# A change to a kernel

A Trainium2 kernel in Tile. Each change is traced through the code before it is run; then its result is given, and at the end why.

## The inputs

The reference program's inputs, by name, type and shape:

~~~text
x: float32 [2, 1024, 256]
ctx_768: float32 [2, 77, 192]
L0_attn_Wq: float32 [256, 256]
L0_attn_Wk: float32 [256, 256]
L0_attn_Wv: float32 [256, 256]
L0_attn_Wo: float32 [256, 256]
L0_attn_last_k_init: float32 [63, 16, 16]
L0_attn_last_v_init: float32 [63, 16, 16]
L0_xattn_w_q: float32 [256, 1024]
L0_xattn_w_k: float32 [192, 1024]
L0_xattn_w_v: float32 [192, 1024]
L0_xattn_w_out: float32 [1024, 256]
L0_xattn_b_out: float32 [256]
L0_ffn_shared_w1: float32 [256, 1024]
L0_ffn_shared_b1: float32 [1024]
L0_ffn_shared_w2: float32 [1024, 256]
L0_ffn_shared_b2: float32 [256]
L0_ffn_router_w: float32 [256, 8]
L0_ffn_router_b: float32 [8]
L0_ffn_exp_w1: float32 [8, 256, 1024]
L0_ffn_exp_b1: float32 [8, 1024]
L0_ffn_exp_w2: float32 [8, 1024, 256]
L0_ffn_exp_b2: float32 [8, 256]
~~~

## The kernel

This version passes the check below. Parts that the changes do not touch are left out, as marked.

~~~python
import heapq
from contextlib import ExitStack
import einops
import numpy as np
import concourse.bass as bass
import concourse.tile as tile
from concourse import mybir
from concourse._compat import with_exitstack
F32 = mybir.dt.float32
F16 = mybir.dt.float16
BF16 = mybir.dt.bfloat16
I32 = mybir.dt.int32
AF = mybir.ActivationFunctionType
ALU = mybir.AluOpType
AX = mybir.AxisListType
PSUM = bass.MemoryType.PSUM
DRAM = bass.MemoryType.DRAM
ET = mybir.EngineType
B = 2
L = 1024
D = 256
T = B * L
H = 16
DH = 16
NP = H // 2
U = 8
UB = U // B
TU = T // U
TT = TU // 128
XH = 16
XD = 64
NC_ = 77
CD = 192
NR = XH * NC_
NCHK = (NR + 127) // 128
FF = 1024
NE = 8
NT = T // 128
NSLOT = (2 * T + NE * 127) // 128
EPS = 1e-5
S_X = 256.0
S_W = 64.0
S_Q = 16.0
S_P = 1024.0
S_O = 16.0
S_A = 64.0
S_XP = 4096.0
S_G = 16.0
PSTAGS = {"a": 3, "b": 2, "c": 3}
class _Val:
    def __init__(self):
        self.v = None
class _Root:
    def __init__(self, plan, name, shape, dtype, pool=None, tag=None, bufs=1, ap=None):
        self.plan, self.name, self.shape, self.dtype = plan, name, list(shape), dtype
        self.pool, self.tag, self.bufs, self.ap = pool, tag or name, bufs, ap
        self.writes, self.reads, self.base, self.ops = [], [], [], []
    def real(self):
        if self.ap is None:
            self.ap = self.pool.p.tile(self.shape, self.dtype, tag=self.tag, name=self.name, bufs=self.bufs)
        return self.ap
class _Lazy:
    def __init__(self, root, shape, chain=()):
        self.root, self.shape, self.chain = root, tuple(shape), chain
    @property
    def dtype(self):
        return self.root.dtype
    def _new(self, shape, step):
        return _Lazy(self.root, shape, self.chain + (step,))
# ... lines 70 to 83 left out
    def rearrange(self, pat, **kw):
        d = np.broadcast_to(np.int8(0), self.shape)
        return self._new(einops.rearrange(d, pat, **kw).shape, ("rearrange", pat, kw))
    def unsqueeze(self, ax):
        s = list(self.shape)
        s.insert(ax, 1)
        return self._new(s, ("unsqueeze", ax))
    def to_broadcast(self, shape):
        return self._new(shape, ("to_broadcast", shape))
    def bitcast(self, dt):
        return self._new(self.shape, ("bitcast", dt))
    def real(self):
        a = self.root.real()
        for st in self.chain:
            if st[0] == "get":
                a = a[tuple(bass.ds(x.v, 1) if isinstance(x, _Val) else x for x in st[1])]
            elif st[0] == "rearrange":
                a = a.rearrange(st[1], **st[2])
            else:
                a = getattr(a, st[0])(*st[1:])
        return a
class _Off:
    def __init__(self, ap):
        self.ap = ap
def _free(a):
    n = 1
    for s in a.shape[1:]:
        n *= s
    return n
def _real(a):
    if isinstance(a, _Lazy):
        return a.real()
    if isinstance(a, _Off):
        return bass.IndirectOffsetOnAxis(ap=a.ap.real(), axis=0)
    return a
class _Op:
    __slots__ = ("i", "eng", "cost", "lat", "deps", "roots", "calls", "prio", "func", "succ", "ndep", "start", "end", "stage", "meth")
    def __init__(self, i, eng):
        self.i, self.eng, self.cost, self.lat = i, eng, 0.0, 0.0
        self.deps, self.roots, self.calls = set(), [], []
        self.func, self.succ, self.ndep, self.start, self.end = None, [], 0, 0.0, 0.0
        self.stage, self.meth = None, None
class _Eng:
    def __init__(self, plan, name):
        self._p, self._n = plan, name
    def __getattr__(self, m):
        def call(*a, **k):
            return self._p.record(self._n, m, a, k)
        return call
class _Pool:
    def __init__(self, plan, op=None):
        self.plan, self.p, self.op, self.roots, self.n = plan, None, op, [], 0
    def tile(self, shape, dtype, name, tag=None, bufs=1):
        r = _Root(self.plan, name, shape, dtype, self, tag, BUFS.get(tag, bufs))
        self.roots.append(r)
        return _Lazy(r, shape)
_TABLE = {AF.Exp: 0, AF.Gelu: 1}
def _lat(a, b):
    if a == b:
        return 0.9 if a == "SP" else 0.06
    return {("ACT", "PE"): 0.31, ("PE", "ACT"): 0.27, ("ACT", "DVE"): 0.15, ("POOL", "ACT"): 0.07}.get((a, b), 0.2)
class _Plan:
    def __init__(self, tc):
        self.tc, self.nc = tc, tc.nc
        self.ops, self.group_, self.pool_ops = [], None, []
        self.stage, self.span_ = None, None
    def pool(self, name, **kw):
        cm = ExitStack()
        p = _Pool(self)
        def enter():
            p.p = cm.enter_context(self.tc.tile_pool(name=name, bufs=1, **kw))
        p.op = self._boundary(enter, ())
        p.close = lambda: self._boundary(cm.close, p.roots)
        return p
    def _boundary(self, fn, roots):
        o = self._op("NONE")
        if self.pool_ops:
            o.deps.add(self.pool_ops[-1].i)
        for r in roots:
            o.deps.update(r.ops)
        o.calls.append(fn)
        self.pool_ops.append(o)
        return o
    def span(self, stage, t0, t1):
        if self.span_:
            i0, a, b = self.span_
            n = len(self.ops) - i0
            for j in range(n):
                self.ops[i0 + j].prio = a + (b - a) * j / n
        self.stage, self.span_ = stage, (len(self.ops), t0, t1)
    def _op(self, eng):
        o = _Op(len(self.ops), eng)
        o.prio = 0.0
        self.ops.append(o)
        return o
    def external(self, ap, name):
        return _Lazy(_Root(self, name, ap.shape, ap.dtype, ap=ap), ap.shape)
    def group(self):
        return _Group(self)
    def _access(self, o, reads, writes):
# ... lines 184 to 193 left out
        for r in writes:
            if r.reads:
                r.base = r.reads + r.writes
                r.writes, r.reads = [], []
            o.deps.update(r.base)
            if o.i not in r.writes[-1:]:
                r.writes.append(o.i)
        o.deps.discard(o.i)
    def record(self, eng, m, a, k):
        ins, outs = [], []
        if m == "value_load":
            outs_, ins_ = [], [a[1]]
        else:
            outs_ = [k["out"]] if "out" in k else [a[0]]
            if k.get("accum_out") is not None:
                outs_.append(k["accum_out"])
            rest = list(a) if "out" in k else list(a[1:])
            rest += [v for n, v in k.items() if n not in ("out", "accum_out")]
            ins_ = [x.ap if isinstance(x, _Off) else x for x in rest]
            if m == "matmul" and k.get("start") is False:
                ins_.append(outs_[0])
# ... lines 215 to 217 left out
        lo = [x for x in outs_ if isinstance(x, _Lazy)]
        o = self.group_ if self.group_ is not None else self._op(eng)
        if o.eng is None:
            o.eng = eng
# ... lines 222 to 225 left out
        o.stage, o.meth = self.stage, m
        self._cost(o, eng, m, a, k, outs_[0] if outs_ else None, [x for x in ins_ if isinstance(x, (_Lazy, bass.AP))])
        nc = self.nc
        e = {"PE": nc.tensor, "ACT": nc.scalar, "DVE": nc.vector, "POOL": nc.gpsimd, "SP": nc.sync}[eng]
        if m == "value_load":
            val, src, kw = a[0], a[1], k
            def go():
                val.v = nc.values_load(src.real(), **kw)
        else:
            def go():
                after = k.get("after")
                kk = {n: _real(v) for n, v in k.items() if n != "after"}
                r = getattr(e, m)(*[_real(v) for v in a], **kk)
                if after is not None:
                    after(r)
                return r
        o.calls.append(go)
        return o
    def _cost(self, o, eng, m, a, k, out, ins):
        n = _free(out) if out is not None else 0
        ps = any(isinstance(x, _Lazy) and x.root.pool is not None and x.root.tag in PSTAGS for x in ins)
        if m == "value_load":
            o.cost += 0.1
        elif eng == "PE":
            if m == "transpose":
                c = TRC
            else:
                f32 = k["lhsT"].dtype == F32
                c = (max(n, 128) / 2.4 * 4 if f32 else max(n, 56) / 2.4) / 1000 + 0.003
            o.cost += c
        elif eng == "ACT":
            c = ((50 if ps else 92) + 0.833 * n) / 1000
            if isinstance(k.get("bias"), _Lazy):
                c += 0.093
# ... lines 260 to 275 left out
        elif m == "dma_start":
            o.cost += 0.5
            nb = 1
            for s in out.shape:
                nb *= s
            o.lat += 2.4 + nb * (2 if out.dtype in (F16, BF16) else 4) / 250e3
        else:
            if m == "tensor_reduce":
                n = _free(ins[0])
            o.cost += (180 + (1.0 if m in ("memset", "iota") else 2.2) * n) / 1000
    def schedule(self):
        ops = self.ops
# ... lines 288 to 296 left out
        order, t = [], 0.0
        free = {e: 0.0 for e in ("PE", "ACT", "DVE", "POOL", "SP", "NONE")}
        ready = {e: [] for e in free}
        pend, done = [], []
# ... lines 301 to 305 left out
        def fits(o):
            for r in o.roots:
                if r.pool is not None and r not in placed:
                    key = (r.pool, r.tag)
                    need = sum(1 for q in o.roots if q.pool is r.pool and q.tag == r.tag and q not in placed)
                    if live.get(key, 0) + need > r.bufs:
                        return False
            return True
        while n < len(ops):
            progress = True
            while progress:
                progress = False
                for e in free:
# ... lines 319 to 321 left out
                    while ready[e]:
                        pr, i = heapq.heappop(ready[e])
                        o = ops[i]
                        if fits(o) and not (o.func == 1 and self.exp_left):
                            pick = o
                            break
                        skipped.append((pr, i))
                        if len(skipped) > 400:
                            break
# ... lines 331 to 334 left out
                    o = pick
                    progress = True
                    n += 1
                    c = o.cost
# ... lines 339 to 353 left out
                    for q in o.succ:
                        lat = 0.0 if e == "NONE" else o.lat + _lat(e, ops[q].eng)
                        heapq.heappush(pend, (t + c + lat, q))
            if n >= len(ops):
                break
            cand = [x for x in (done[0][0] if done else None, pend[0][0] if pend else None) if x is not None]
            cand += [f for e, f in free.items() if f > t + 1e-9 and ready[e]]
            if not cand:
# ... lines 362 to 380 left out
    def issue(self):
        self.span(None, 0, 0)
        self.exp_left = sum(1 for o in self.ops if o.func == 0)
        for o in self.schedule():
            for c in o.calls:
                c()
class _Group:
    def __init__(self, plan):
        self.plan = plan
    def __enter__(self):
        self.plan.group_ = self.plan._op(None)
        return self.plan.group_
    def __exit__(self, *a):
        self.plan.group_ = None
        return False
PER = 30
SPANS = {"init": (0, 20), "qkv": (-30, 0), "prep": (10, 80), "sload": (150, 200), "self": (30, 60), "cross": (80, 110),
         "norm": (108, 115), "route": (320, 330), "shared": (320, 400), "moe": (400, 630)}
TRC = 0.056
BUFS = {}
@with_exitstack
def tile_decoder_layer(ctx: ExitStack, tc: tile.TileContext, x, wqT, wkT, wvT, woP, kin, vin, ctxT,
# ... lines 403 to 405 left out
    V, A, G, PE, SP = (_Eng(pl, n) for n in ("DVE", "ACT", "POOL", "PE", "SP"))
    ld = SP.dma_start
    out = pl.external(out, "out")
    dram = pl.pool("dram", space=DRAM)
    ps = pl.pool("ps", space=PSUM)
    cp = pl.pool("cp")
    def bank(name, tag):
        return ps.tile([128, 512], F32, tag=tag, name=name, bufs=PSTAGS[tag])
    def split(hi, lo, src, scale):
        A.activation(hi, src, AF.Copy, scale=scale)
        V.scalar_tensor_tensor(lo, src, scale, hi, ALU.mult, ALU.subtract)
    def span(name, u=0):
        t0, t1 = SPANS[name]
        pl.span(f"{name}{u}", t0 + PER * u, t1 + PER * u)
    span("init")
    PASS = ((0, 0), (0, 1), (1, 0))
    def mm3(p, lhsT, rhs, n, before=(), deps=()):
        with pl.group() as o:
            o.deps.update(d.i for d in deps)
            for r in before:
                o.deps.update(r.root.reads or r.root.base)
            i = 0
            for k in range(n):
                for a, b in PASS:
                    PE.matmul(p, lhsT=lhsT(k, a), rhs=rhs(k, b), start=(i == 0), stop=(i == 3 * n - 1))
                    i += 1
    ident = cp.tile([128, 128], F32, name="ident")
    G.memset(ident, 0.0)
    G.affine_select(ident, ident, [[-1, 128]], ALU.not_equal, 1.0, base=0, channel_multiplier=1)
    identb = cp.tile([128, 128], BF16, name="identb")
    V.tensor_copy(identb, ident)
    mhalf = cp.tile([128, 16], F32, name="mhalf")
    G.memset(mhalf, -0.5)
    lg = cp.tile([128, NT, NE], F32, name="lg")
    x2d = [dram.tile([128, TT, D], F32, name=f"x2d{u}") for u in range(U)]
    x3td = [dram.tile([128, 2, 2, TU], F16, name=f"x3td{u}") for u in range(U)]
    xnd = dram.tile([T + 128, D], F32, name="xnd")
    info = dram.tile([128 * NSLOT, 2], F32, name="info")
    sp = pl.pool("sp", side="right")
    s1 = sp.tile([128, 2, 2, FF], F16, name="s1")
    s2 = sp.tile([128, 2, 8, D], F16, name="s2")
    sb1 = sp.tile([128, 8], F32, name="sb1")
    sb2b = sp.tile([128, D], F32, name="sb2b")
    def load_split(src, hi, lo, name, shape):
        st = sp.tile(shape, F32, tag="wst", name=name, bufs=4)
        ld(out=st, in_=src)
        split(hi, lo, st, S_W)
    def load_ffn(w1, w2, hi1, lo1, hi2, lo2, name):
        for k in range(2):
            for n in range(2):
                ns = slice(n * 512, (n + 1) * 512)
                load_split(w1[k * 128:(k + 1) * 128, ns], hi1[:, k, ns], lo1[:, k, ns], f"{name}1{k}{n}", [128, 512])
        for q in range(4):
            load_split(w2[q * 256:(q + 1) * 256, :].rearrange("(f p) d -> p f d", p=128),
                       hi2[:, q * 2:q * 2 + 2, :], lo2[:, q * 2:q * 2 + 2, :], f"{name}2{q}", [128, 2, D])
    wp = pl.pool("wp")
    pa = pl.pool("pa")
    pb = pl.pool("pb")
    pr = pl.pool("pr", side="right")
    xu = {}
    def load_x(u):
        xu[u] = []
        for t in range(TT):
            xt = pa.tile([128, D], F32, tag="x", name=f"x{u}_{t}", bufs=8)
            r = u * TU + t * 128
            ld(out=xt, in_=x[r:r + 128, :])
            xu[u].append(xt)
    load_x(0)
    wq_s, wk_s, wv_s, wo_s = [
        (wp.tile([128, 2, D], F16, name=n + "h"), wp.tile([128, 2, D], F16, name=n + "l"))
        for n in ("wq", "wk", "wv", "wo")
    ]
    for i, (w, (hi, lo)) in enumerate(((wkT, wk_s), (wqT, wq_s), (wvT, wv_s))):
        st = pr.tile([128, 2, D], F32, tag="wst0", name=f"wst{i}", bufs=2)
        ld(out=st, in_=w.rearrange("(k p) o -> p k o", p=128))
        split(hi, lo, st, S_W)
    kis = pr.tile([128, 2, 64], F32, name="kis")
    ld(out=kis, in_=kin.rearrange("(m p) j -> p m j", p=128))
    kih = wp.tile([128, 2, 2, 64], F16, name="kih")
    split(kih[:, 0], kih[:, 1], kis, S_Q)
    vis = pr.tile([64, D], F32, name="vis")
    ld(out=vis, in_=vin)
    vini = wp.tile([64, 2, NP, 33], F16, name="vini")
    V.memset(vini[:, 0, :, 32:33], S_Q)
    V.memset(vini[:, 1, :, 32:33], 0.0)
    split(vini[:, 0, :, 0:32], vini[:, 1, :, 0:32], vis.rearrange("p (a b) -> p a b", a=NP), S_Q)
    qs = [pa.tile([128, NP, TU // 64, 2, 64], F16, name=f"qs{i}") for i in range(2)]
    ks = [pa.tile([128, NP, TU + 64], F16, name=f"ks{i}") for i in range(2)]
    va = [[pa.tile([128, 2, NP, 33], F16, name=f"va{i}_{t}") for t in range(TT)] for i in range(2)]
    vs = [[pa.tile([128, 2, NP, 33], F16, name=f"vs{i}_{t}") for t in range(TT)] for i in range(2)]
    for i in range(2):
        G.memset(qs[i][0:64, :, :, 1, :], 0.0)
        G.memset(qs[i][64:128, :, :, 0, :], 0.0)
        for t in range(TT):
            V.memset(va[i][t][:, 0, :, 32:33], S_Q)
            V.memset(va[i][t][:, 1, :, 32:33], 0.0)
    mask = wp.tile([128, 4, 128], BF16, name="mask")
    V.memset(mask, 0.0)
    for par in range(2):
        m = mask[par * 64:(par + 1) * 64]
        G.affine_select(m, m, [[0, 4], [1, 128]], ALU.is_ge, -1e30, base=-1, channel_multiplier=-1)
        G.affine_select(m, m, [[0, 4], [-1, 128]], ALU.is_ge, -1e30, base=64, channel_multiplier=1)
    qd = [dram.tile([2, D, TU], F16, name=f"qd{u}") for u in range(U)]
    def layernorm(xt, name):
        st = pa.tile([128, TT, 6], F32, tag="lnst", name=name + "st", bufs=3)
        mv = pa.tile([128, TT, 2], F32, tag="lnmv", name=name + "mv", bufs=3)
        for t in range(TT):
            V.bn_stats(st[:, t, :], xt[t])
            V.bn_aggr(mv[:, t, :], st[:, t, :])
        ve = pa.tile([128, TT], F32, tag="lnve", name=name + "ve", bufs=3)
        G.tensor_scalar(ve, mv[:, :, 1], EPS, None, ALU.add)
        r = pa.tile([128, TT], F32, tag="lnr", name=name + "r", bufs=3)
        G.tensor_tensor(r, ve, mhalf[:, 0:TT], ALU.pow)
        q = pa.tile([128, TT], F32, tag="lnq", name=name + "q", bufs=3)
        V.tensor_tensor(q, r, r, ALU.mult)
        V.scalar_tensor_tensor(q, q, -0.5, ve, ALU.mult, ALU.mult)
        V.scalar_tensor_tensor(r, q, 1.5, r, ALU.add, ALU.mult)
        xn = []
        for t in range(TT):
            n = pa.tile([128, D], F32, tag="xn", name=f"{name}xn{t}", bufs=5)
            V.tensor_scalar(n, xt[t], mv[:, t, 0:1], r[:, t:t + 1], ALU.subtract, ALU.mult)
            xn.append(n)
        return xn
    def transposed(xn, name):
        p = bank(name + "p", "c")
        with pl.group():
            for k in range(2):
                PE.transpose(p[:, k * 128:(k + 1) * 128], xn[:, k * 128:(k + 1) * 128], ident)
        xT = pa.tile([128, 2, 2, 128], F16, tag="xT", name=name, bufs=4)
        pv = p[:, :256].rearrange("p (k q) -> p k q", k=2)
        split(xT[:, 0], xT[:, 1], pv, S_X)
        return xT
    def stage_qkv(u):
        hb = u % UB
        xn = layernorm(xu[u], f"a{u}")
        xT = pa.tile([128, 2, 2, TU], F16, tag="xnT", name=f"aT{u}", bufs=2)
        p = bank(f"aTp{u}", "c")
        with pl.group():
            for k in range(2):
                for t in range(TT):
                    PE.transpose(p[:, k * TU + t * 128:k * TU + (t + 1) * 128], xn[t][:, k * 128:(k + 1) * 128], ident)
        split(xT[:, 0], xT[:, 1], p.rearrange("p (k q) -> p k q", k=2), S_X)
        tq, tk = qs[u % 2], ks[u % 2]
        for nm, w in (("k", wk_s), ("q", wq_s)):
            st = pa.tile([128, 2, 2, TU], F16, tag=nm + "st", name=f"{nm}st{u}", bufs=2)
            p = bank(f"{nm}p{u}", "c")
            for m in range(2):
                mm3(p[:, m * TU:(m + 1) * TU], lambda k, a: w[a][:, k, m * 128:(m + 1) * 128],
                    lambda k, b: xT[:, b, k, :], 2)
            split(st[:, 0], st[:, 1], p.rearrange("p (m q) -> p m q", m=2), S_Q / (S_W * S_X))
            for m in range(2):
                if nm == "q":
                    ld(out=qd[u][:, m * 128:(m + 1) * 128, :].rearrange("h p t -> p h t"), in_=st[:, :, m, :])
                    for r in range(4):
                        base = m * 64 + r * 16
                        ld(out=tq[base:base + 16, :, :, m, :],
                           in_=qd[u][r // 2, m * 128:(m + 1) * 128].rearrange(
                               "(d a) (k t) -> d (a k) t", d=DH, t=64))
                else:
                    for r in range(4):
                        base = m * 64 + r * 16
                        ld(out=tk[base:base + 16, :, 64:], in_=st[:, r % 2, m, :])
                        if hb == 0:
                            ld(out=tk[base:base + 16, :, 0:64], in_=kih[:, r % 2, m, :])
            if nm == "k" and hb > 0:
                ld(out=tk[:, :, 0:64], in_=ks[(u - 1) % 2][:, :, TU:])
        cv, cs = va[u % 2], vs[u % 2]
        for t in range(TT):
            p = bank(f"vp{u}{t}", "c")
            mm3(p[:, :D], lambda k, a: xT[:, a, k, t * 128:(t + 1) * 128], lambda k, b: wv_s[b][:, k, :], 2,
                before=(cv[t],))
            pv = p[:, :D].rearrange("p (a b) -> p a b", a=NP)
            split(cv[t][:, 0, :, 0:32], cv[t][:, 1, :, 0:32], pv, S_Q / (S_W * S_X))
            ld(out=cs[t][64:128], in_=cv[t][0:64])
            if t > 0:
                ld(out=cs[t][0:64], in_=cv[t - 1][64:128])
            elif hb == 0:
                ld(out=cs[t][0:64], in_=vini)
            else:
                ld(out=cs[t][0:64], in_=va[(u - 1) % 2][TT - 1][64:128])
    span("qkv", 0)
    stage_qkv(0)
    span("prep")
    st = pr.tile([128, 2, D], F32, tag="wst0", name="wst3", bufs=2)
    ld(out=st, in_=woP.rearrange("(k p) o -> p k o", p=128))
    split(wo_s[0], wo_s[1], st, S_W)
    rw_s = (wp.tile([128, 2, NE], F16, name="rwh"), wp.tile([128, 2, NE], F16, name="rwl"))
    rst = pr.tile([128, 2, NE], F32, name="rst")
    ld(out=rst, in_=rw.rearrange("(k p) e -> p k e", p=128))
    split(rw_s[0], rw_s[1], rst, S_W)
    a_hi = [wp.tile([128, 2, NR], F16, name=f"a_hi{b}") for b in range(B)]
    a_lo = [wp.tile([128, 2, NR], F16, name=f"a_lo{b}") for b in range(B)]
    vw = [[wp.tile([128, NCHK, D], F16, name=f"vw{b}{hl}") for hl in range(2)] for b in range(B)]
    cst = pr.tile([96, 2, 2 * NC_], F32, name="cst")
    ld(out=cst, in_=ctxT.rearrange("(k p) j -> p k j", p=96))
    wks = pr.tile([96, 2, XH * XD], F32, name="wks")
    ld(out=wks, in_=xwk.rearrange("(k p) j -> p k j", p=96))
    wqs = pr.tile([128, 8, D], F32, name="wqs")
    ld(out=wqs, in_=xwqT.rearrange("(m p) c -> p m c", p=128))
    wvs = pr.tile([96, 2, XH * XD], F32, tag="wks", name="wvs")
    ld(out=wvs, in_=xwv.rearrange("(k p) j -> p k j", p=96))
    wos = pr.tile([128, 8, D], F32, tag="wqs", name="wos")
    ld(out=wos, in_=xwo.rearrange("(m p) c -> p m c", p=128))
    vwd = [[dram.tile([NR, D], F16, name=f"vwd{b}{hl}") for hl in range(2)] for b in range(B)]
    kt = [pr.tile([128, 2 * NC_], F32, name=f"kt{m}") for m in range(8)]
    vt = [pr.tile([128, 2 * NC_], F32, tag=f"kt{m}", name=f"vt{m}") for m in range(8)]
    def kv(w, o, e):
        for m in range(8):
            p = bank(f"kvp{e}{m}", "a")[:, :2 * NC_]
            with pl.group():
                for k in range(2):
                    PE.matmul(p, lhsT=w[:, k, m * 128:(m + 1) * 128], rhs=cst[:, k, :], start=(k == 0), stop=(k == 1))
            if e:
                A.copy(o[m], p)
            else:
                V.tensor_copy(o[m], p)
    kv(wks, kt, 0)
    for h in range(XH):
        m, r = divmod(h, 2)
        rs = slice(r * 64, r * 64 + 64)
        for k in range(2):
            p = bank(f"ap{h}{k}", "ab"[k])[:, :2 * NC_]
            PE.matmul(p, lhsT=wqs[rs, m, k * 128:(k + 1) * 128], rhs=kt[m][rs, :], start=True, stop=True)
            for b in range(B):
                split(a_hi[b][:, k, h * NC_:(h + 1) * NC_], a_lo[b][:, k, h * NC_:(h + 1) * NC_],
                      p[:, b * NC_:(b + 1) * NC_], S_A * XD ** -0.5)
    kv(wvs, vt, 1)
    for b in range(B):
        for h4 in range(4):
            vst = pr.tile([NC_, 2, 2, 2, D], F16, tag="vst", name=f"vst{b}{h4}", bufs=1)
            for r in range(2):
                p = bank(f"vwp{b}{h4}{r}", "ab"[r])
                for i in range(2):
                    rs = slice(r * 64, r * 64 + 64)
                    PE.matmul(p[:NC_, i * D:(i + 1) * D], lhsT=vt[h4 * 2 + i][rs, b * NC_:(b + 1) * NC_],
                              rhs=wos[rs, h4 * 2 + i, :], start=True, stop=True)
                split(vst[:, 0, :, r, :], vst[:, 1, :, r, :], p[:NC_].rearrange("p (a b) -> p a b", a=2), S_W)
            for hl in range(2):
                ld(out=vwd[b][hl][h4 * 4 * NC_:(h4 + 1) * 4 * NC_, :].rearrange("(h j) d -> j h d", h=4),
                   in_=vst[:, hl].rearrange("p i r d -> p (i r) d"))
        for hl in range(2):
            t = vw[b][hl]
            ld(out=t[:, 0:NCHK - 1, :], in_=vwd[b][hl][0:(NCHK - 1) * 128, :].rearrange("(c p) d -> p c d", p=128))
            ld(out=t[0:NR - (NCHK - 1) * 128, NCHK - 1, :], in_=vwd[b][hl][(NCHK - 1) * 128:, :])
    pr.close()
    sq_ = pl.pool("sq", side="right")
    pc = pl.pool("pc", side="right")
    bo_b = pc.tile([128, D], F32, name="bo_b")
    ld(out=bo_b, in_=xbo.partition_broadcast(128))
    rb_b = pc.tile([128, NE], F32, name="rb_b")
    ld(out=rb_b, in_=rb.partition_broadcast(128))
    zt = pc.tile([128, D], F32, name="zt")
    G.memset(zt, 0.0)
    ld(out=xnd[T:, :], in_=zt)
    ld(out=out[T:, :], in_=zt)
    SC = DH ** -0.5 / (S_Q * S_Q)
    def stage_self(u):
        tq, tk = qs[u % 2], ks[u % 2]
        cv, cs = va[u % 2], vs[u % 2]
        xt = xu[u]
        for t in range(TT):
            oT = pb.tile([128, 2, 2, 2, 64], F16, tag="oT", name=f"oT{u}{t}", bufs=2)
            for hb in range(2):
                blk = 2 * t + hb
                vsrc = (cs, cv)[hb][t]
                pm = pb.tile([128, NP, 128], F32, tag="pm", name=f"pm{u}{blk}", bufs=2)
                ptr = pb.tile([128, 2, NP, 128], F16, tag="ptr", name=f"ptr{u}{blk}", bufs=2)
                for g in range(2):
                    p = bank(f"s{u}{blk}{g}", "a")
                    pv = p.rearrange("p (a b) -> p a b", a=4)
                    with pl.group():
                        PE.matmul(p, lhsT=identb, rhs=mask.rearrange("p a b -> p (a b)"), start=True, stop=False,
                                  skip_group_check=True)
                        for a in range(4):
                            PE.matmul(pv[:, a, :], lhsT=tq[:, g * 4 + a, blk, :, :].rearrange("p c q -> p (c q)"),
                                      rhs=tk[:, g * 4 + a, blk * 64:blk * 64 + 128], start=False, stop=(a == 3),
                                      skip_group_check=True)
                    nm = pb.tile([128, 4], F32, tag="nm", name=f"nm{u}{blk}{g}", bufs=4)
                    V.tensor_reduce(nm, pv, AX.X, ALU.max, negate=True)
                    gs = slice(g * 4, g * 4 + 4)
                    G.tensor_scalar(nm, nm, SC, None, ALU.mult)
                    for a in range(4):
                        A.activation(pm[:, g * 4 + a, :], pv[:, a, :], AF.Exp, bias=nm[:, a:a + 1], scale=SC)
                for g in range(2):
                    p = bank(f"pt{u}{blk}{g}", "b")
                    with pl.group():
                        for a in range(4):
                            PE.transpose(p[:, a * 128:(a + 1) * 128], pm[:, g * 4 + a, :], ident)
                    pv = p.rearrange("p (a b) -> p a b", a=4)
                    gs = slice(g * 4, g * 4 + 4)
                    split(ptr[:, 0, gs, :], ptr[:, 1, gs, :], pv, S_P)
                po = bank(f"po{u}{blk}", "c")
                pov = po[:, :NP * 33].rearrange("p (a b) -> p a b", a=NP)
                with pl.group():
                    for a in range(NP):
                        for i, (wi, xi) in enumerate(PASS):
                            PE.matmul(pov[:, a, :], lhsT=ptr[:, xi, a, :], rhs=vsrc[:, wi, a, :],
                                      start=(i == 0), stop=(i == 2))
                rc = pb.tile([128, NP, 1], F32, tag="rc", name=f"rc{u}{blk}", bufs=2)
                V.reciprocal(rc, pov[:, :, 32:33])
                ot = pb.tile([128, NP, DH], F32, tag="ot", name=f"ot{u}{blk}", bufs=2)
                for par in range(2):
                    rs = slice(par * 64, par * 64 + 64)
                    V.tensor_tensor(ot[rs], pov[rs, :, par * 16:par * 16 + 16],
                                    rc[rs].to_broadcast([64, NP, DH]), ALU.mult)
                pot = po[:, 272:400]
                PE.transpose(pot, ot.rearrange("p a b -> p (a b)"), ident)
                split(oT[:, 0, :, hb, :], oT[:, 1, :, hb, :], pot.rearrange("p (c q) -> p c q", c=2), S_O)
            p = bank(f"wo{u}{t}", "c")[:, :D]
            mm3(p, lambda c, a: oT[:, a, c].rearrange("p h q -> p (h q)"), lambda c, b: wo_s[b][:, c, :], 2)
            V.scalar_tensor_tensor(xt[t], p, 1.0 / (S_O * S_W), xt[t], ALU.mult, ALU.add)
    HG = ((0, 6), (6, 11), (11, 16))
    XSC = 1.0 / (S_X * S_A)
    def stage_cross(u):
        b = u // UB
        xt = xu[u]
        xn = layernorm(xt, f"b{u}")
        for t in range(TT):
            xT = transposed(xn[t], f"bT{u}{t}")
            G.tensor_tensor(xt[t], xt[t], bo_b, ALU.add)
            xp = pc.tile([128, XH, NC_], F32, tag="xp", name=f"xp{u}{t}", bufs=2)
            sm = pc.tile([128, XH], F32, tag="sm", name=f"sm{u}{t}", bufs=2)
            for h0, h1 in HG:
                nh = h1 - h0
                p = bank(f"xs{u}{t}{h0}", "a")[:, :nh * NC_]
                aa = (a_hi[b], a_lo[b])
                mm3(p, lambda k, i: xT[:, i, k, :], lambda k, i: aa[i][:, k, h0 * NC_:h1 * NC_], 2)
                pv = p.rearrange("p (a b) -> p a b", a=nh)
                xm = pc.tile([128, nh], F32, tag="xm", name=f"xm{u}{t}{h0}", bufs=4)
                V.tensor_reduce(xm, pv, AX.X, ALU.max, negate=True)
                G.tensor_scalar(xm, xm, XSC, None, ALU.mult)
                for h in range(h0, h1):
                    A.activation(xp[:, h, :], pv[:, h - h0, :], AF.Exp, bias=xm[:, h - h0:h - h0 + 1], scale=XSC,
                                 accum_out=sm[:, h:h + 1])
            V.reciprocal(sm, sm)
            G.tensor_tensor(xp, xp, sm.unsqueeze(2).to_broadcast([128, XH, NC_]), ALU.mult)
            xf = xp.rearrange("p a b -> p (a b)")
            xpt = pc.tile([128, 2, NCHK, 128], F16, tag="xpt", name=f"xpt{u}{t}", bufs=2)
            for g in range(0, NCHK, 4):
                p = bank(f"xt{u}{t}{g}", "b")
                cs_ = list(range(g, min(g + 4, NCHK)))
                full = [c for c in cs_ if (c + 1) * 128 <= NR]
                with pl.group():
                    for c in cs_:
                        n = min(128, NR - c * 128)
                        PE.transpose(p[:n, (c - g) * 128:(c - g + 1) * 128], xf[:, c * 128:c * 128 + n], ident)
                pv = p.rearrange("p (a b) -> p a b", a=4)
                nf = len(full)
                split(xpt[:, 0, g:g + nf, :], xpt[:, 1, g:g + nf, :], pv[:, :nf, :], S_XP)
                if nf < len(cs_):
                    n = NR - cs_[-1] * 128
                    split(xpt[:n, 0, g + nf, :], xpt[:n, 1, g + nf, :], pv[:n, nf, :], S_XP)
            p = bank(f"xo{u}{t}", "c")[:, :D]
            with pl.group():
                for c in range(NCHK):
                    n = min(128, NR - c * 128)
                    for i, (xi, w) in enumerate(((0, 0), (0, 1), (1, 0))):
                        PE.matmul(p, lhsT=xpt[:n, xi, c, :], rhs=vw[b][w][:n, c, :],
                                  start=(c == 0 and i == 0), stop=(c == NCHK - 1 and i == 2))
            V.scalar_tensor_tensor(xt[t], p, 1.0 / (S_XP * S_W), xt[t], ALU.mult, ALU.add)
    def stage_norm3(u):
        xt = xu[u]
# ... lines 768 to 770 left out
        for t in range(TT):
            r = u * TU + t * 128
            ld(out=xnd[r:r + 128, :], in_=xn[t])
            xT = transposed(xn[t], f"cT{u}{t}")
            ld(out=x3td[u][:, :, :, t * 128:(t + 1) * 128].rearrange("p a k q -> p (a k) q"),
               in_=xT.rearrange("p a k q -> p (a k) q"))
            p = bank(f"lg{u}{t}", "c")[:, :NE]
            mm3(p, lambda k, a: xT[:, a, k, :], lambda k, b: rw_s[b][:, k, :], 2)
            V.scalar_tensor_tensor(lg[:, u * TT + t, :], p, 1.0 / (S_X * S_W), rb_b, ALU.mult, ALU.add)
    span("sload")
    ld(out=sb1, in_=sb1T)
    ld(out=sb2b, in_=sb2.partition_broadcast(128))
# ... lines 783 to 796 left out
    pa.close()
    wp.close()
    span("route")
    ew = pl.pool("ew")
    rt = pl.pool("rt", side="right")
    shp = [128, NT, NE]
    def rtile(name, shape=None, dt=F32):
        return rt.tile(shape or shp, dt, name=name)
    def bc(t):
        return t.unsqueeze(2).to_broadcast(shp)
    it8 = rtile("it8")
    G.iota(it8, [[0, NT], [-1, NE]], base=NE, channel_multiplier=0, allow_small_or_imprecise_dtypes=True)
    tri = rtile("tri", [128, 128], F16)
    G.memset(tri, 1.0)
    G.affine_select(tri, tri, [[1, 128]], ALU.is_gt, 0.0, base=0, channel_multiplier=-1)
    ones = rtile("ones", [128, 128], F16)
    G.memset(ones, 1.0)
    toki = rtile("toki", [128, NT], I32)
    G.iota(toki, [[128, NT]], base=0, channel_multiplier=1)
    thr = rtile("thr", [128, NE, NT])
    G.iota(thr, [[0, NE], [128, NT]], base=0, channel_multiplier=0, allow_small_or_imprecise_dtypes=True)
    slj = rtile("slj", [128, NSLOT, NE])
    G.iota(slj, [[1, NSLOT], [0, NE]], base=0, channel_multiplier=0, allow_small_or_imprecise_dtypes=True)
    ini = rtile("ini", [128, NSLOT, 2])
    G.memset(ini[:, :, 1], 0.0)
    G.iota(ini[:, :, 0].bitcast(I32), [[0, NSLOT]], base=T, channel_multiplier=1)
    first = ld(out=info.rearrange("(p a) c -> p a c", p=128), in_=ini)
    m = rtile("m", [128, NT])
# ... lines 825 to 854 left out
    mf = mh.rearrange("p a b -> p (a b)")
    pc = bank("pcnt", "c")
    PE.matmul(pc[:, 0:128], lhsT=tri, rhs=mf, start=True, stop=True)
    PE.matmul(pc[:, 128:256], lhsT=ones, rhs=mf, start=True, stop=True)
    tot = rtile("tot")
    V.tensor_copy(tot, pc[:, 128:256].rearrange("p (a b) -> p a b", a=NT))
# ... lines 861 to 877 left out
    sli = cp.tile([128, NSLOT], I32, name="sli")
# ... lines 879 to 895 left out
    V.tensor_single_scalar(sq, si, 7, op=ALU.logical_shift_right)
    V.tensor_single_scalar(si, si, 127, op=ALU.bitwise_and)
    V.tensor_single_scalar(si, si, NSLOT, op=ALU.mult)
    V.tensor_tensor(sidx, si, sq, ALU.add)
    scat = []
    def apart(r):
        i = r.ins
        if scat:
            tc.declare_no_dep(i, group="scatter", reason="every record goes to a slot of its own")
        tc.add_to_no_dep_group("scatter", i)
        scat.append(i)
# ... lines 907 to 910 left out
    slot = cp.tile([128, NSLOT, 2], F32, name="slot")
    ld(out=slot, in_=info.rearrange("(p a) c -> p a c", p=128))
    rt.close()
    span("shared")
    w1t = ew.tile([128, 2, NE, 2, FF], F16, name="w1t")
    w2t = ew.tile([128, 2, NE, 8, D], F16, name="w2t")
    def shared(u):
        xT = sq_.tile([128, 2, 2, TU], F16, tag="x3T", name=f"x3T{u}", bufs=2)
        ld(out=xT, in_=x3td[u])
        xt = []
        po = []
        for t in range(TT):
            xx = sq_.tile([128, D], F32, tag="x2", name=f"x2{u}{t}", bufs=3)
            ld(out=xx, in_=x2d[u][:, t, :])
            V.tensor_tensor(xx, xx, sb2b, ALU.add)
            xt.append(xx)
            po.append(bank(f"so{u}{t}", "c")[:, :D])
        for mp in range(4):
            p = bank(f"sh{u}{mp}", "a")
            g = sq_.tile([128, 2, TU], F32, tag="sg", name=f"sg{u}{mp}", bufs=2)
            for mm in range(2):
                f = mp * 2 + mm
                mm3(p[:, mm * TU:(mm + 1) * TU], lambda k, a: s1[:, a, k, f * 128:(f + 1) * 128],
                    lambda k, b: xT[:, b, k, :], 2, deps=(last_exp,))
            for mm in range(2):
                f = mp * 2 + mm
                A.activation(g[:, mm, :], p[:, mm * TU:(mm + 1) * TU], AF.Gelu, bias=sb1[:, f:f + 1],
                             scale=1.0 / (S_X * S_W))
            gT = sq_.tile([128, 2, 2, TU], F16, tag="gT", name=f"gT{u}{mp}", bufs=5)
            split(gT[:, 0], gT[:, 1], g, S_G)
            with pl.group():
                for t in range(TT):
                    for mm in range(2):
                        f = mp * 2 + mm
                        for i, (xi, wi) in enumerate(PASS):
                            PE.matmul(po[t], lhsT=gT[:, xi, mm, t * 128:(t + 1) * 128], rhs=s2[:, wi, f, :],
                                      start=(f == 0 and i == 0), stop=(f == 7 and i == 2))
        for t in range(TT):
            V.scalar_tensor_tensor(xt[t], po[t], 1.0 / (S_G * S_W), xt[t], ALU.mult, ALU.add)
            r = u * TU + t * 128
            ld(out=out[r:r + 128, :], in_=xt[t])
    for u in range(U):
# ... lines 953 to 958 left out
    def stage1(j):
        xr = mo.tile([128, D], F32, tag="xr", name=f"xr{j}", bufs=3)
        G.indirect_dma_start(out=xr, out_offset=None, in_=xnd[:, :], in_offset=_Off(slot[:, j, 0:1].bitcast(I32)))
        eb = mo.tile([128, FF], F32, tag="eb", name=f"eb{j}", bufs=2)
        G.indirect_dma_start(out=eb, out_offset=None, in_=eb1[:, :], in_offset=_Off(sli[:, j:j + 1]))
        ec = mo.tile([128, D], F32, tag="ec", name=f"ec{j}", bufs=2)
        G.indirect_dma_start(out=ec, out_offset=None, in_=eb2[:, :], in_offset=_Off(sli[:, j:j + 1]))
        e = _Val()
        PE.value_load(e, sli[0:1, j:j + 1], engines=[ET.PE], min_val=0, max_val=NE - 1,
                      skip_runtime_bounds_check_because=why)
        p = bank(f"xrp{j}", "c")
        with pl.group():
            for k in range(2):
                PE.transpose(p[:, k * 128:(k + 1) * 128], xr[:, k * 128:(k + 1) * 128], ident)
        xT = mo.tile([128, 2, 256], F16, tag="xrT", name=f"xrT{j}", bufs=3)
        split(xT[:, 0], xT[:, 1], p[:, :256], S_X)
        hs = []
        for n in range(2):
            h = mo.tile([128, 512], F32, tag="h", name=f"h{j}{n}", bufs=4)
            hs.append(h)
            ns = slice(n * 512, (n + 1) * 512)
            p = bank(f"hp{j}{n}", "a")
            mm3(p, lambda k, a: xT[:, a, k * 128:(k + 1) * 128], lambda k, b: w1t[:, b, e, k, ns], 2)
            V.scalar_tensor_tensor(h, p, 1.0 / (S_X * S_W), eb[:, ns], ALU.mult, ALU.add)
            A.activation(h, h, AF.Gelu)
        return hs, e, ec
    def stage2(j, hs, e, ec):
        gT = []
        for n in range(2):
            gt = mo.tile([128, 2, 4, 128], F16, tag="egT", name=f"egT{j}{n}", bufs=3)
            gT.append(gt)
            p = bank(f"gp{j}{n}", "b")
            with pl.group():
                for c in range(4):
                    PE.transpose(p[:, c * 128:(c + 1) * 128], hs[n][:, c * 128:(c + 1) * 128], ident)
            split(gt[:, 0], gt[:, 1], p.rearrange("p (a b) -> p a b", a=4), S_G)
        p = bank(f"yp{j}", "c")[:, :D]
        mm3(p, lambda f, a: gT[f // 4][:, a, f % 4, :], lambda f, b: w2t[:, b, e, f, :], 8)
        y = mo.tile([128, D], F32, tag="y", name=f"y{j}", bufs=2)
        V.scalar_tensor_tensor(y, p, 1.0 / (S_G * S_W), ec, ALU.mult, ALU.add)
        V.tensor_scalar(y, y, slot[:, j, 1:2], None, ALU.mult)
        G.indirect_dma_start(out=out[:, :], out_offset=_Off(slot[:, j, 0:1].bitcast(I32)),
# ... lines 1001 to 1013 left out
    ps.close()
    dram.close()
    pl.issue()
_INS = ["x", "wqT", "wkT", "wvT", "woP", "kin", "vin", "ctxT", "xwqT", "xwk", "xwv", "xwo", "xbo", "sw1", "sb1T",
        "sw2", "sb2", "rw", "rb", "ew1", "eb1", "ew2", "eb2"]
_OUTS = [((T + 128, D), "float32")]
# ... lines 1020 to 1025 left out
    rows = np.arange(D).reshape(NP, 2, DH).transpose(1, 2, 0).reshape(D)
# ... lines 1027 to 1038 left out
def kernel(**inputs):
# ... lines 1040 to 1044 left out
    for name in _INS:
        a = np.ascontiguousarray(lay[name])
        arrays[f"in_{name}_dram"] = a
        args.append(nc.dram_tensor(f"in_{name}_dram", a.shape, mybir.dt.from_np(a.dtype), kind="ExternalInput").ap())
    for i, (shape, dtype) in enumerate(_OUTS):
        args.append(nc.dram_tensor(f"out_{i}_dram", shape, mybir.dt.from_np(np.dtype(dtype)),
# ... lines 1051 to 1056 left out
~~~

## The check

Each version is built for the chip and then run in the instruction-level simulator with its race detector on. The run must end, and the outputs must be finite and agree with the reference within bounds. A version can fail by a data race, a semaphore race, a deadlock, NaN or inf, wrong values, a read of memory that it has not written, or a refusal by the build. The simulator fills memory that was never written with NaN and refuses most reads of bytes that still belong to an earlier tile. Tile gives a tile its slot at its first write; tiles of one tag take their slots in the order in which the code first writes them, while other ready work may be reordered; a deadlock over slots is found when the kernel is built.

## Change 1, to the kernel above

~~~diff
--- before.py
+++ after.py
@@ -481,8 +481,10 @@
         split(hi, lo, st, S_W)
     kis = pr.tile([128, 2, 64], F32, name="kis")
     ld(out=kis, in_=kin.rearrange("(m p) j -> p m j", p=128))
-    kih = wp.tile([128, 2, 2, 64], F16, name="kih")
+    kih = pr.tile([128, 2, 2, 64], F16, name="kih")
     split(kih[:, 0], kih[:, 1], kis, S_Q)
+    kid = dram.tile([128, 2, 2, 64], F16, name="kid")
+    ld(out=kid, in_=kih)
     vis = pr.tile([64, D], F32, name="vis")
     ld(out=vis, in_=vin)
     vini = wp.tile([64, 2, NP, 33], F16, name="vini")
@@ -494,8 +496,8 @@
     va = [[pa.tile([128, 2, NP, 33], F16, name=f"va{i}_{t}") for t in range(TT)] for i in range(2)]
     vs = [[pa.tile([128, 2, NP, 33], F16, name=f"vs{i}_{t}") for t in range(TT)] for i in range(2)]
     for i in range(2):
-        G.memset(qs[i][0:64, :, :, 1, :], 0.0)
-        G.memset(qs[i][64:128, :, :, 0, :], 0.0)
+        G.memset(qs[i][0:64], 0.0)
+        V.memset(qs[i][64:128], 0.0)
         for t in range(TT):
             V.memset(va[i][t][:, 0, :, 32:33], S_Q)
             V.memset(va[i][t][:, 1, :, 32:33], 0.0)
@@ -505,7 +507,8 @@
         m = mask[par * 64:(par + 1) * 64]
         G.affine_select(m, m, [[0, 4], [1, 128]], ALU.is_ge, -1e30, base=-1, channel_multiplier=-1)
         G.affine_select(m, m, [[0, 4], [-1, 128]], ALU.is_ge, -1e30, base=64, channel_multiplier=1)
-    qd = [dram.tile([2, D, TU], F16, name=f"qd{u}") for u in range(U)]
+    qd = [dram.tile([128, 2, 2, TU], F16, name=f"qd{u}") for u in range(U)]
+    kd = [dram.tile([128, 2, 2, TU], F16, name=f"kd{u}") for u in range(U)]
     def layernorm(xt, name):
         st = pa.tile([128, TT, 6], F32, tag="lnst", name=name + "st", bufs=3)
         mv = pa.tile([128, TT, 2], F32, tag="lnmv", name=name + "mv", bufs=3)
@@ -553,20 +556,18 @@
                 mm3(p[:, m * TU:(m + 1) * TU], lambda k, a: w[a][:, k, m * 128:(m + 1) * 128],
                     lambda k, b: xT[:, b, k, :], 2)
             split(st[:, 0], st[:, 1], p.rearrange("p (m q) -> p m q", m=2), S_Q / (S_W * S_X))
-            for m in range(2):
+            dd = (qd if nm == "q" else kd)[u]
+            ld(out=dd, in_=st)
+            for r in range(4):
+                rows = slice(r * 32, r * 32 + 32)
                 if nm == "q":
-                    ld(out=qd[u][:, m * 128:(m + 1) * 128, :].rearrange("h p t -> p h t"), in_=st[:, :, m, :])
-                    for r in range(4):
-                        base = m * 64 + r * 16
-                        ld(out=tq[base:base + 16, :, :, m, :],
-                           in_=qd[u][r // 2, m * 128:(m + 1) * 128].rearrange(
-                               "(d a) (k t) -> d (a k) t", d=DH, t=64))
+                    for m in range(2):
+                        ld(out=tq[r * 32 + m * 16:r * 32 + m * 16 + 16, :, :, m, :],
+                           in_=dd[:, r // 2, m].rearrange("(d a) (k t) -> d a k t", d=DH, t=64))
                 else:
-                    for r in range(4):
-                        base = m * 64 + r * 16
-                        ld(out=tk[base:base + 16, :, 64:], in_=st[:, r % 2, m, :])
-                        if hb == 0:
-                            ld(out=tk[base:base + 16, :, 0:64], in_=kih[:, r % 2, m, :])
+                    ld(out=tk[rows, :, 64:], in_=dd[:, r % 2].rearrange("(d a) m t -> m d a t", d=DH))
+                    if hb == 0:
+                        ld(out=tk[rows, :, 0:64], in_=kid[:, r % 2].rearrange("(d a) m t -> m d a t", d=DH))
             if nm == "k" and hb > 0:
                 ld(out=tk[:, :, 0:64], in_=ks[(u - 1) % 2][:, :, TU:])
         cv, cs = va[u % 2], vs[u % 2]
@@ -593,8 +594,7 @@
     rst = pr.tile([128, 2, NE], F32, name="rst")
     ld(out=rst, in_=rw.rearrange("(k p) e -> p k e", p=128))
     split(rw_s[0], rw_s[1], rst, S_W)
-    a_hi = [wp.tile([128, 2, NR], F16, name=f"a_hi{b}") for b in range(B)]
-    a_lo = [wp.tile([128, 2, NR], F16, name=f"a_lo{b}") for b in range(B)]
+    aw = [wp.tile([128, 2, B, NR], F16, name=f"aw{hl}") for hl in range(2)]
     vw = [[wp.tile([128, NCHK, D], F16, name=f"vw{b}{hl}") for hl in range(2)] for b in range(B)]
     cst = pr.tile([96, 2, 2 * NC_], F32, name="cst")
     ld(out=cst, in_=ctxT.rearrange("(k p) j -> p k j", p=96))
@@ -620,15 +620,17 @@
             else:
                 V.tensor_copy(o[m], p)
     kv(wks, kt, 0)
-    for h in range(XH):
-        m, r = divmod(h, 2)
-        rs = slice(r * 64, r * 64 + 64)
-        for k in range(2):
-            p = bank(f"ap{h}{k}", "ab"[k])[:, :2 * NC_]
-            PE.matmul(p, lhsT=wqs[rs, m, k * 128:(k + 1) * 128], rhs=kt[m][rs, :], start=True, stop=True)
-            for b in range(B):
-                split(a_hi[b][:, k, h * NC_:(h + 1) * NC_], a_lo[b][:, k, h * NC_:(h + 1) * NC_],
-                      p[:, b * NC_:(b + 1) * NC_], S_A * XD ** -0.5)
+    for k in range(2):
+        for h0, h1 in ((0, 3), (3, 6), (6, 9), (9, 12), (12, 14), (14, 16)):
+            nh = h1 - h0
+            p = bank(f"ap{h0}{k}", "ab"[k])[:, :2 * nh * NC_]
+            for h in range(h0, h1):
+                m, r = divmod(h, 2)
+                rs = slice(r * 64, r * 64 + 64)
+                PE.matmul(p.rearrange("p (b h j) -> p b h j", b=B, h=nh)[:, :, h - h0, :],
+                          lhsT=wqs[rs, m, k * 128:(k + 1) * 128], rhs=kt[m][rs, :], start=True, stop=True)
+            split(aw[0][:, k, :, h0 * NC_:h1 * NC_], aw[1][:, k, :, h0 * NC_:h1 * NC_],
+                  p.rearrange("p (b j) -> p b j", b=B), S_A * XD ** -0.5)
     kv(wvs, vt, 1)
     for b in range(B):
         for h4 in range(4):
@@ -728,8 +730,7 @@
             for h0, h1 in HG:
                 nh = h1 - h0
                 p = bank(f"xs{u}{t}{h0}", "a")[:, :nh * NC_]
-                aa = (a_hi[b], a_lo[b])
-                mm3(p, lambda k, i: xT[:, i, k, :], lambda k, i: aa[i][:, k, h0 * NC_:h1 * NC_], 2)
+                mm3(p, lambda k, i: xT[:, i, k, :], lambda k, i: aw[i][:, k, b, h0 * NC_:h1 * NC_], 2)
                 pv = p.rearrange("p (a b) -> p a b", a=nh)
                 xm = pc.tile([128, nh], F32, tag="xm", name=f"xm{u}{t}{h0}", bufs=4)
                 V.tensor_reduce(xm, pv, AX.X, ALU.max, negate=True)
~~~

### Trace

1. The hunks, in order.
- H1: `kih` moves from `wp` to `pr`; new DRAM tile `kid` [128,2,2,64] loaded from `kih`.
- H2: the `qs[i]` memsets cover whole halves; partitions 64:128 go to VectorE.
- H3: `qd` becomes [128,2,2,TU]; new DRAM `kd`.
- H4: `st` goes whole to `qd`/`kd`; `tq`, `tk` are loaded from DRAM with rows `r*32 + m*16 + d`.
- H5: `a_hi`/`a_lo` become `aw[hl]` [128,2,B,NR].
- H6: the `ap` loop packs 2 or 3 heads into one PSUM tile of tag "a" (k=0) or "b" (k=1), with one `split` per tile.
- H7: the cross matmul reads `aw[i][:, k, b, ...]`.

2. H1. `split(kih[:, 0], kih[:, 1], kis, S_Q)` writes all of `kih`, and `ld(out=kid, in_=kih)` is now its only reader after `split`, recorded before `pr.close()`. Does unit u=4 (UB=4, hb=0) read a closed pool? It reads `kid`, in `dram`, which closes at the end. `pr` grows by 2·2·64·2 = 512 bytes per partition while `wp` loses 512; the total during prep is unchanged.

3. H2. The score matmul reads `tq[:, g*4+a, blk, :, :]` over all 128 rows and both c. Each row must hold zero in the other head's column. The memsets zero all of `qs[i]`, shape [128,8,4,2,64]; the loads write only `[..., m, :]` on rows `r*32+m*16..+16`. So rows 0:16 have c=1 zero, rows 16:32 have c=0 zero, for every u with the same parity. The loads overwrite memset bytes, a write after write on one tile, which Tile tracks. A VectorE memset of F16 SBUF starting at partition 64 is legal.

4. H3, H4, layout. TU=256. `dd[:, r//2, m]` is [128,256]; `(d a) (k t) -> d a k t` gives [16,8,4,64], equal to `tq[16 rows, :, :, m, :]` = [16,8,4,64]. For k, `dd[:, r%2]` is [128,2,256], rearranged to [m=2,d=16,a=8,t=256], 65536 elements; `tk[rows, :, 64:]` is [32,8,256], also 65536. Row `r*32+m*16+d` receives head half m, feature d, for both q and k.
- r=0: q hi, k hi. r=1: q hi, k lo. r=2: q lo, k hi. r=3: q lo, k lo.
These are the same four products as before. `kid[:, r%2]` gives [2,16,8,64] against `tk[rows, :, 0:64]` = [32,8,64], 16384 each. The source has four dims that do not merge (steps 256, 8192, 1024, 1 for `kd`); whether the builder lowers that rank in one DMA, the Trainium skill does not say. The partition blocking sits on the DRAM side. `ld(out=dd, in_=st)` writes every byte before the reads, and each u has its own `kd`. The carry `tk[:, :, 0:64] <- ks[(u-1)%2][:, :, TU:]` copies all 128 rows and follows the new layout. `_access` is partly left out; the order of instructions at issue cannot be read from it.

5. H5, H7. Old size: 4 tiles × 2·1232·2 = 19712 bytes. New: 2 × 2·2·1232·2 = 19712. The groups (0,3)…(14,16) cover h 0..16 for both k, so all of `aw` is written. `aw[i][:, k, b, h0*77:h1*77]` is contiguous, [128, nh·77], as before.

6. H6, shapes and values. For nh=3, `p` is 2·3·77 = 462 columns ≤ 512; for nh=2, 308. Head h writes columns `b*nh*77 + (h-h0)*77 + j`: output [128,2,77], 154 elements, matching `kt[m][rs, :]` = [64,154] ordered (b j). Each matmul has `start=True, stop=True`. The Trainium skill, "PSUM — Partial Sum Buffer", states that the first-matmul flag clears the written bits of the bank and leaves the data. Nothing accumulates here, so earlier heads' columns survive. The `split` view `p (b j)` has j = (h j), matching `aw[...][:, k, :, h0*77:h1*77]`. The values are right if the writes land cleanly.

7. H6, row tiles. `rs = slice(r*64, r*64+64)` sets the start partition of both `lhsT` and `rhs`, which selects the row tile of the array.
- k=0, group (0,3), tile `ap00`: h=0 rows 0:64 (m=0), h=1 rows 64:128 (m=0), h=2 rows 0:64 (m=1).
- Group (3,6): h=3 r=1, h=4 r=0, h=5 r=1.
- Last group (14,16): h=14 r=0, h=15 r=1.
Every tile is one bank, and every output spans partitions 0:128, all four quadrants. In every group, neighbouring matmuls use different row tiles and write the same bank and quadrants. In the old loop each (h,k) had its own `bank(...)` with one matmul. The nearby `vwp` loop takes `bank(f"vwp{b}{h4}{r}", "ab"[r])`, one tile per row tile, so no bank there mixes the two.

8. Does anything separate h=0 from h=1? The PSUM page of the Trainium skill states that different row tiles cannot access one PSUM bank at the same time and that software must synchronise them; two such writes raise the collision error even though their columns differ. The Trainium skill, "TensorE: Matmul & The Clock Gate", states that matmuls start and end in program order, yet matmuls on different row tiles run concurrently, starting about 4 ns apart. Program order therefore does not keep the writes apart. Tile gives two TensorE instructions queue order only. No reader lies between them: `split` comes after the `for h` loop, and the matmuls write disjoint columns. Waits on `kt[m]` do not separate them either: h=0 and h=1 read the same tile `kt[0]` and `wqs`, both ready before h=0. Another matmul placed between them by the plan adds no wait on completion by itself. The two writes to the bank are unsynchronised in all 12 groups, which is a PSUM bank conflict.

9. H6, slots. Tags "a" (3) and "b" (2) now serve 6 tiles each in place of 16. Each tile is released after its `split`, which needs only its own matmuls and `aw`. No cycle over slots arises. The ScalarE and VectorE reads in `split` are chained through `hi`.

10. Weighing. H1, H2, H3, H5 and H7 close on the lines quoted. H4 is right in layout; its open point is the four-dim DMA source, a possible refusal at build that the printed lines do not settle. The conflict in H6 follows from the printed lines and holds on every schedule, first at h=0 and h=1 in `ap00`, so it ranks above that possibility. The forecast is failure by a PSUM bank conflict between TensorE writes from different row tiles.

Verdict before the run: it fails with a data race (chance of passing: 12 in 100).

### Result

The version failed with a data race.

~~~text
PsumBankConflict: PSUM bank conflict (core 0): PE WRITE(ap01_500) and the earlier PE WRITE(ap01_500) both use PSUM bank 6, partitions 0-31, and nothing orders them: the earlier instruction is PE instruction #13 and engine PE is only synchronized with PE instructions through #6. PSUM collision: two Tensor Engine matmuls from different row tiles (stationary operands at SBUF partitions 0 and 64, tiling mode 64x128) write the same PSUM bank quadrant (partitions 0-127 and 0-127) without ordering. The PE array runs different row tiles of one tiling mode concurrently; on trn2 this is NRT error 1004 (PSUM_COLLISION) at 4 or more fp32 columns per matmul and silently wrong sums at 1-2 columns.
Prior Instruction I-501 :  PE Matmult wait:S[DMAHW4_49]>=32 out=[dt.float32@ap01_500_set:[[512, 128], [231, 2], [1, 77]]] in=[dt.float32@kt0_251_set:[[154, 64], [1, 154]], dt.float32@wqs_135_set+128:[[2048, 64], [1, 128]]] start_tensor_calc=True stop_tensor_calc=True tile_size=(64, 128) tile_position=(0, 0) 
Current Instruction I-502 :  PE Matmult out=[dt.float32@ap01_500_set+77:[[512, 128], [231, 2], [1, 77]]] in=[dt.float32@kt0_251_set+9856:[[154, 64], [1, 154]], dt.float32@wqs_135_set+131200:[[2048, 64], [1, 128]]] start_tensor_calc=True stop_tensor_calc=True tile_size=(64, 128) tile_position=(64, 0) 
~~~

## Trying a fix

Step 8 found it. In `ap01_500` (`h0` = 0, `k` = 1), I-501 is head 0 at tile position (0, 0) and I-502 is head 1 at (64, 0), both in bank 6. A repair must pack only heads of one parity per PSUM tile.

~~~diff
--- before.py
+++ after.py
@@ -622,14 +622,17 @@
     kv(wks, kt, 0)
     for k in range(2):
-        for h0, h1 in ((0, 3), (3, 6), (6, 9), (9, 12), (12, 14), (14, 16)):
-            nh = h1 - h0
-            p = bank(f"ap{h0}{k}", "ab"[k])[:, :2 * nh * NC_]
-            for h in range(h0, h1):
-                m, r = divmod(h, 2)
+        for m0, m1 in ((0, 3), (3, 6), (6, 8)):
+            nh = m1 - m0
+            for r in range(2):
                 rs = slice(r * 64, r * 64 + 64)
-                PE.matmul(p.rearrange("p (b h j) -> p b h j", b=B, h=nh)[:, :, h - h0, :],
-                          lhsT=wqs[rs, m, k * 128:(k + 1) * 128], rhs=kt[m][rs, :], start=True, stop=True)
-            split(aw[0][:, k, :, h0 * NC_:h1 * NC_], aw[1][:, k, :, h0 * NC_:h1 * NC_],
-                  p.rearrange("p (b j) -> p b j", b=B), S_A * XD ** -0.5)
+                p = bank(f"ap{m0}{k}{r}", "ab"[k])[:, :2 * nh * NC_]
+                for m in range(m0, m1):
+                    PE.matmul(p.rearrange("p (b h j) -> p b h j", b=B, h=nh)[:, :, m - m0, :],
+                              lhsT=wqs[rs, m, k * 128:(k + 1) * 128], rhs=kt[m][rs, :], start=True, stop=True)
+                for b in range(B):
+                    hi, lo = [w[:, k, b, :].rearrange("p (m r j) -> p m r j", r=2, j=NC_)[:, m0:m1, r, :]
+                              for w in aw]
+                    split(hi, lo, p[:, b * nh * NC_:(b + 1) * nh * NC_].rearrange("p (h j) -> p h j", h=nh),
+                          S_A * XD ** -0.5)
     kv(wvs, vt, 1)
     for b in range(B):
~~~

Each tile now holds one `r`, so its matmuls share a row tile and queue order suffices. The 12 tiles remain, at most 462 columns each; head `2*m + r` still lands at its old place, through 24 splits. The remaining risk is H2: `_access` gives no edge between a memset and a later load without a read between, so the plan might issue them in reverse and zero the loaded queries. The early memsets make that unlikely. Chance of passing: 82 in 100.

The patched version passed the check.

The run confirms that the conflict reported for `ap01` is gone and that values agree; the patched version was not run on a chip. The patch cures the fault and keeps 12 packed tiles, giving up one `split` per tile for two. "must pack only heads of one parity" is too strong: ordering the two row tiles' writes would also do. The forecast's remark on `_access` leans partly on left-out lines. H2 was not tested alone.

## Why change 1 failed

The rule is in the Trainium skill, "PSUM — Partial Sum Buffer": software must keep different row tiles from writing one bank and quadrant at the same time, even at disjoint columns. Before the change each (h, k) had its own `bank(...)` with one matmul, so no tile mixed row tiles. A chip would be harmed: by that page, at 154 columns per matmul, error 1004 (not run).

The trace in hindsight. The forecast was right; steps 7 and 8 decided it. Step 10's place, "first at h=0 and h=1 in `ap00`", is not what the run reported: it names `ap01`, k=1, same heads. Step 4 is false in "four dims that do not merge": the d step 8192 is 8 times the a step 1024 and a has 8 entries, so on the source d and a merge into one dim of 128. The doubt in steps 4 and 10 over that DMA source is settled: the kernel built, and the patched version keeps those loads. Step 8's claim that nothing orders the pair leaned partly on `_access` and `schedule`, partly left out; the run confirms it for the reported pair. "In all 12 groups" (step 8) and "on every schedule" (step 10) are not shown by the run. Step 10's claim that H2 closes on the lines quoted goes too far: Tile keeps a memset and a load of the same bytes in the order in which the plan issues them, and the printed lines of `_access` give no edge between two writes with no read between.

To carry over. When several matmuls are packed into one PSUM tile, list the start partition of each stationary operand; where operands from different row tiles (0 and 64 here) of one tiling mode write the same quadrants, they need separate banks, or a wait or an explicit drain between the writes, even with disjoint columns.
